# A change to a kernel

A Trainium2 kernel in raw Bass. Each change is traced through the code before it is run; then its result is given, and at the end why.

## The inputs

From the reference program:

~~~python
kernel_name = 'mk_seq_preln_d2_jaxref_r8_2a11ef'
~~~

The reference program's inputs, by name, type and shape:

~~~text
L0_attn_x: float32 [1, 1024, 256]
L0_attn_Wq: float32 [256, 256]
L0_attn_bq: float32 [256]
L0_attn_Wk: float32 [256, 256]
L0_attn_bk: float32 [256]
L0_attn_Wv: float32 [256, 256]
L0_attn_bv: float32 [256]
L0_attn_Wo: float32 [256, 256]
L0_attn_bo: float32 [256]
L0_ffn_wq_gate: int32 [704, 256]
L0_ffn_s_gate: float32 [704]
L0_ffn_wq_up: int32 [704, 256]
L0_ffn_s_up: float32 [704]
L0_ffn_wq_down: int32 [256, 704]
L0_ffn_s_down: float32 [256]
L1_attn_Wq: float32 [256, 256]
L1_attn_Wk: float32 [256, 256]
L1_attn_Wv: float32 [256, 256]
L1_attn_Wo: float32 [256, 256]
L1_ffn_gate_w: float32 [256, 768]
L1_ffn_up_w: float32 [256, 768]
L1_ffn_down_w: float32 [768, 256]
L1_ffn_gate_scale: float32 [768]
L1_ffn_up_scale: float32 [768]
L1_ffn_down_scale: float32 [256]
~~~

## The kernel

This version passes the check below. Parts that the changes do not touch are left out, as marked.

~~~python
from contextlib import ExitStack
import numpy as np
import concourse.bass as bass
from concourse import mybir
P = 128
T, C = 1024, 256
NH, HD = 16, 16
HID0, HID1 = 704, 768
NT = T // P
CH = 512
NC = T // CH
CJ = C // P
G = 4
NG = NH // G
TPC = CH // P
LAYERS = 2
HT = 6
NEG = -3.0e38
EPS = 1e-5
ZERO_POINT = 128.0
SCALE = float(HD) ** -0.5
F32, BF16, FP16, I32 = mybir.dt.float32, mybir.dt.bfloat16, mybir.dt.float16, mybir.dt.int32
ALU = mybir.AluOpType
ACT = mybir.ActivationFunctionType
AX_X = mybir.AxisListType.X
Q_PARTS = (0, 0, 0, 1, 1, 2)
K_PARTS = (2, 0, 1, 0, 1, 0)
QK_ROWS = len(Q_PARTS) * HD
ALIBI_ROWS = (3, 0)
MAX_ROWS = 2
K_MAX = [QK_ROWS + a for a in ALIBI_ROWS]
K_EXP = [k + MAX_ROWS for k in K_MAX]
def qk_job(n):
    return n // 2 % CJ, n // (2 * CJ), n % 2
N_QK = CJ * NC * 2
def hid_rows(layer, ht):
    return min(P, (HID0, HID1)[layer] - ht * P)
def ring_a_jobs():
    jobs = []
    for L in range(LAYERS):
# ... lines 41 to 46 left out
        gates = [("gate", L, c, ht) for c in range(NC) for ht in range(HT)]
        turns = [("ffnT", L, t) for t in range(NT)] if L == 0 else []
        jobs += turns[0:TPC] + gates[0:1] + turns[TPC:] + gates[1:]
    return jobs
def ring_b_jobs():
    jobs = []
    for L in range(LAYERS):
# ... lines 54 to 61 left out
        ups = [("up", L, c, ht) for c in range(NC) for ht in range(HT)]
        turns = [("ffnT", L, t) for t in range(NT)] if L == 1 else []
        jobs += turns[0:TPC] + ups[0:1] + turns[TPC:] + ups[1:]
        jobs += [("down", L, t) for t in range(NT)]
    return jobs
A_AT = {job: n for n, job in enumerate(ring_a_jobs())}
B_AT = {job: n for n, job in enumerate(ring_b_jobs())}
def max_items(c):
    items = []
    if c > 0:
        items += [(qt, 0, (h,), 0, CH * c) for qt in range(TPC) for h in range(G)]
    for qt in reversed(range(TPC)):
        keys = P * (qt + 1)
        per = CH // keys
        items += [(qt, 1, tuple(range(h, h + per)), CH * c, keys) for h in range(0, G, per)]
    return items
CGS = [(0, 0), (1, 0), (2, 0), (0, 1), (1, 1), (2, 1), (3, 1), (3, 0)]
N_CG = len(CGS)
M_BANKS = 3
T_LAG = 2
TURN_AHEAD = 5
FIRST_HALF_AFTER = 5
QK_FIRST = 2
V_FIRST = (5, 2)
FIRST_TURN_AHEAD = 7
W1_AFTER = 4
FIRST_MAX_BEFORE = 6
PV_LAG = 1
W8_DOWN_AT = 3
def attention_order():
    entries = []
    waiting = []
    for cg in range(N_CG):
        for n, it in enumerate(max_items(CGS[cg][1])):
            entries.append(("max", cg, it))
            if waiting and n == T_LAG:
                entries.append(("turn", waiting.pop()))
        waiting.append(cg)
    entries.append(("turn", waiting.pop()))
    order, done = [], 0
    def upto(n):
        nonlocal done
        while done < min(n, len(entries)):
            order.append(entries[done])
            done += 1
    turned = {e[1]: n + 1 for n, e in enumerate(entries) if e[0] == "turn"}
    def wide(s):
        cg, kt = exp_steps()[s]
        return (CH - max(kt * P - CGS[cg][1] * CH, 0)) / CH
    at, needed = 0.0, []
    for s, (cg, kt) in enumerate(exp_steps()):
        if kt == 0:
            needed.append((at, turned[cg] + (TURN_AHEAD if cg else FIRST_TURN_AHEAD)))
        at += wide(s)
    def pace(w):
        here = max(y for x, y in needed if x <= w)
        for x0, y0 in needed:
            for x1, y1 in needed:
                if x0 <= w < x1:
                    here = max(here, y0 + (y1 - y0) * (w - x0) / (x1 - x0))
        return int(here)
    at = 0.0
    for s in range(len(exp_steps())):
        upto(pace(at))
        order.append(("exp", s, 0))
# ... lines 127 to 131 left out
        at += wide(s)
    upto(len(entries))
    for s in range(len(exp_steps()) - PV_LAG, len(exp_steps())):
        order.append(("pv", s))
    return order
def exp_steps():
    return [(cg, kt) for cg in range(N_CG) for kt in range(TPC * (CGS[cg][1] + 1))]
STEPS = exp_steps()
ORDER = attention_order()
N_MAX = sum(e[0] in ("max", "turn") for e in ORDER)
LAST_STEP = {cg: max(s for s, x in enumerate(STEPS) if x[0] == cg) for cg in range(N_CG)}
def step_span(s):
    cg, kt = STEPS[s]
    g, c = CGS[cg]
    return g, c, kt, max(kt * P - c * CH, 0), kt * P >= c * CH
STEEP = [h for h in range(NH) if (P - 1) * 2.0 ** (-0.5 * (h + 1)) > 80.0]
TRI = [s for s in range(len(STEPS)) if step_span(s)[4]]
TRI_AT = {s: n for n, s in enumerate(TRI)}
N_TRI = len(TRI)
def alibi_tail():
# ... lines 152 to 154 left out
    bias = slopes[:, None] * (np.arange(T, dtype=np.float32) - np.float32(T - 1))[None, :]
    rest = bias.astype(np.float32) / np.float32(SCALE)
    rows = []
    for _ in range(3):
        part = rest.astype(bf16)
        rows.append(part)
        rest = rest - part.astype(np.float32)
    rows += [np.ones((NH, T), bf16)] * (MAX_ROWS + ALIBI_ROWS[0])
    return np.stack(rows)
def two_layer_kernel(nc, a, out, tail):
    with ExitStack() as ctx:
        def sb(name, shape, dt):
            return ctx.enter_context(nc.sbuf_tensor(name, shape, dt))
        def sem(name):
            return ctx.enter_context(nc.semaphore(name))
        ps = ctx.enter_context(nc.psum_tensor("ps", [P, 8, CH], F32))
# ... lines 171 to 173 left out
        xhl = xnT[:, :, :].bitcast(FP16).rearrange("p j (s t) -> p j s t", s=2)
        parts = sb("parts", [P, 4, 3, CH], BF16)
        rest = sb("rest", [P, 2, CH], F32)
        qS = sb("qS", [P, NC, NH, CH], BF16)
        kS = sb("kS", [P, NH, T], BF16)
        v1 = sb("v1", [P, NT, NH, 2 * HD], F32)
        prob = sb("prob", [P, 3, G, CH], F32)
        oT = sb("oT", [P, NG, T], F32)
        onT = sb("onT", [P, 2, CJ, P], F32)
        rec = sb("rec", [P, 2, NH], F32)
        mx = sb("mx", [P, 2, TPC, G, 2], F32)
        mm = sb("mm", [P, 2, TPC * G], F32)
        mneg = sb("mneg", [P, 2, 2, G, TPC], BF16)
        mT = sb("mT", [2 * G * TPC, 2, P], BF16)
        w0 = sb("w0", [P, 4, CJ, C], F32)
        w1r = oT[:, :, :].rearrange("p g t -> p (g t)")[:, 0:4 * CJ * C].rearrange(
            "p (m j i) -> p m j i", m=4, j=CJ)
        w1T = sb("w1T", [P, 4, CJ, C], F32)
        bqk = sb("bqk", [P, 2, CJ], F32)
        bv = sb("bv", [P, CJ], F32)
        bo = sb("bo", [P, C], F32)
        flat = prob[:, :, :, :].rearrange("p r g q -> p (r g q)")
        after_lead = 2 * HT * C + CJ * HID0
        slot_words = 3 * CH // 2
        in_xn = xn[:, :, :].rearrange("p t i -> p (t i)")
        def half_words(words):
            return words.bitcast(BF16).rearrange("p (r q) -> p r q", r=3)
        part_slots = [parts[:, n] for n in range(4)]
        part_slots += [half_words(flat[:, after_lead + n * slot_words:after_lead + (n + 1) * slot_words]) for n in range(2)]
        part_slots += [half_words(in_xn[:, n * slot_words:(n + 1) * slot_words]) for n in range(2)]
        g0 = flat[:, 0:2 * HT * C].rearrange("p (m k i) -> p m k i", m=2, k=HT)
        d0 = flat[:, 2 * HT * C:2 * HT * C + CJ * HID0].rearrange("p (j i) -> p j i", j=CJ)
        s0 = sb("s0", [P, 2, HT], F32)
        sd0 = sb("sd0", [P, CJ], F32)
        gu0T = sb("gu0T", [P, 2, CJ, HID0], F32)
        d0T = sb("d0T", [P, HT, C], F32)
        w8 = oT[:, :, :].rearrange("p g t -> p (g t)")[:, 0:CJ * HID1]
        w8m = oT[:, :, :].rearrange("p g t -> p (g t)")[:, CJ * HID1:2 * CJ * HID1]
        w8_down = [parts[:, 2 * n:2 * n + 2].rearrange("p n r q -> p (n r q)").bitcast(F32) for n in range(2)]
        gu1 = sb("gu1", [P, 2, CJ, HID1], FP16)
        w0p = gu1[:, :, :, :].rearrange("p m j i -> p (m j i)").bitcast(F32)[:, 0:2 * CJ * C].rearrange(
            "p (m j i) -> p m j i", m=2, j=CJ)
        d1 = w0[:, :, :, :].rearrange("p m j i -> p (m j i)").bitcast(BF16)[:, 0:HT * C].rearrange("p (k i) -> p k i", k=HT)
        s1 = sb("s1", [P, 2, HT], F32)
        sd1 = sb("sd1", [P, C], F32)
        stats = sb("stats", [P, NT, 6], F32)
        mv = sb("mv", [P, NT, 2], F32)
        ve = sb("ve", [P, NT], F32)
        rstd = sb("rstd", [P, NT], F32)
        nhalf = sb("nhalf", [P, NT], F32)
        warm = sb("warm", [P, 1], F32)
        ident = sb("ident", [P, P], F32)
        identb = sb("identb", [P, P], BF16)
        mask_q = sb("mask_q", [P, P], BF16)
        mask_k = sb("mask_k", [P, P], BF16)
        q_flat = qS[:, :, :, :].rearrange("p c h t -> p (c h t)")
        fT = q_flat.bitcast(F32)[:, 0:HT * T].rearrange("p (k t) -> p k t", k=HT)
        f3 = [q_flat[:, n * HT * T:(n + 1) * HT * T].rearrange("p (k t) -> p k t", k=HT) for n in range(2)] + [kS[:, 0:HT]]
        f_whole, f_rest = prob[:, :, 0], prob[:, :, 1]
        y = prob[:, :, 2, 0:C]
        sg = rest
        x_in = [sem(f"x_in{h}") for h in range(2)]
        w0_in, wvo_in = sem("w0_in"), sem("wvo_in")
        w0_turned = sem("w0_turned")
        b0_in, bvo_in = sem("b0_in"), sem("bvo_in")
        w1_in = sem("w1_in")
        ffn0_in = sem("ffn0_in")
        ffn1s_in = sem("ffn1s_in")
        w8_in = sem("w8_in")
        tail_in = sem("tail_in")
        a_full, a_free = sem("a_full"), sem("a_free")
        b_full, b_free = sem("b_full"), sem("b_free")
        s_full, s_free = sem("s_full"), sem("s_free")
        m_full, m_free = sem("m_full"), sem("m_free")
        tri_done = sem("tri_done")
        pv_done, o_taken = sem("pv_done"), sem("o_taken")
        consts, consts_step = sem("consts"), sem("consts_step")
        stats_done, rstd_done, xn_done = sem("stats_done"), sem("rstd_done"), sem("xn_done")
        rstd_step = sem("rstd_step")
        dve_step = sem("dve_step")
        hi_done, mid_done, lo_done = sem("hi_done"), sem("mid_done"), sem("lo_done")
        stacked = [sem(f"stacked{n}") for n in range(N_QK)]
        mneg_done, mT_done = sem("mneg_done"), sem("mT_done")
        m_stacked = [sem(f"m_stacked{k}") for k in range(2)]
        ones_k = sem("ones_k")
        ffn0_w = sem("ffn0_w")
        w8_exp, w8_round = sem("w8_exp"), sem("w8_round")
        bo_done = sem("bo_done")
        x_biased = sem("x_biased")
        f_done = sem("f_done")
        fx_hi = sem("fx_hi")
        f_hi, f_left, f_mid, f_lo = sem("f_hi"), sem("f_left"), sem("f_mid"), sem("f_lo")
        y_done = sem("y_done")
        x_final = sem("x_final")
        stored = sem("stored")
        ctx.enter_context(nc.allow_non_contiguous_dma(reason="biases and scales, a few elements per partition"))
        block = ctx.enter_context(nc.Block())
        N_STEP = len(STEPS)
        def attn_w(L, m):
            if L == 0:
                return w0p[:, m] if m < 2 else w0[:, m]
            return w1T[:, m]
        def by_dim(row):
            return row.rearrange("p (m h d) -> p m d h", m=CJ, d=HD)
        def dim_first(row):
            return row.rearrange("p (m d h) -> p m d h", m=CJ, d=HD)
        @block.sync
        def _(sp):
# ... lines 282 to 299 left out
            sp.dma_start(bo[:], a["L0_attn_bo"].unsqueeze(0).to_broadcast([P, C])).then_inc(bvo_in, 16)
            def spread(L, k):
                mt, c, w = qk_job(k)
                heads = slice(mt * NH // CJ, (mt + 1) * NH // CJ)
                for part, done in enumerate((hi_done, mid_done, lo_done)):
                    sp.wait_ge(done, L * N_QK + k + 1)
                    for r, stands in enumerate((Q_PARTS, K_PARTS)[w]):
                        if stands == part:
                            rows = slice(r, QK_ROWS, len(Q_PARTS))
                            dst = qS[rows, c, heads, :] if w == 0 else kS[rows, heads, c * CH:(c + 1) * CH]
                            sp.dma_start(dst, part_slots[k][:, part]).then_inc(stacked[k], 16)
            def spread_max(L, cg):
                g, c = CGS[cg]
                sp.wait_ge(mT_done, L * N_CG + cg + 1)
                sp.dma_start(qS[K_MAX[L]:K_EXP[L], c, g * G:(g + 1) * G, :], mT[:, cg % 2, :]).then_inc(m_stacked[cg % 2], 16)
            for L in range(LAYERS):
                for k in range(N_QK):
                    if (L, k) == (0, W1_AFTER):
                        for m, n in enumerate(("Wq", "Wk", "Wv", "Wo")):
                            sp.dma_start(w1r[:, m], a[f"L1_attn_{n}"].rearrange("(j p) i -> p j i", p=P)).then_inc(w1_in, 16)
                    if k == FIRST_MAX_BEFORE:
                        spread_max(L, 0)
                    spread(L, k)
                for cg in range(1, N_CG):
                    spread_max(L, cg)
                if L == 0:
                    sp.wait_ge(pv_done, N_STEP)
                    sp.dma_start(kS[K_MAX[1]:K_EXP[1], :, :], tail[ALIBI_ROWS[0]:ALIBI_ROWS[0] + MAX_ROWS]).then_inc(ones_k, 16)
            yout = out.rearrange("o (t p) c -> p (o t) c", p=P)
            for t in range(NT):
                sp.wait_ge(x_final, t + 1)
                sp.dma_start(yout[:, t, :], x[:, t, :]).then_inc(stored, 16)
            sp.wait_ge(stored, 16 * NT)
        @block.gpsimd
        def _(pool):
            k = [0]
            def chain(ins):
                ins.then_inc(consts_step, 1)
                k[0] += 1
                pool.wait_ge(consts_step, k[0])
            nc.gpsimd.memset(v1[:, :, :, HD:2 * HD], 1.0)
            nc.gpsimd.memset(nhalf[:], -0.5)
            nc.gpsimd.memset(ident[:], 0.0)
            nc.gpsimd.memset(identb[:], 0.0)
            nc.gpsimd.memset(mask_q[:], 0.0)
            chain(nc.gpsimd.memset(mask_k[:], 0.0))
            for m in (ident, identb):
                nc.gpsimd.affine_select(out=m[:], in_=m[:], compare_op=ALU.not_equal, fill=1.0, base=0,
                                        pattern=[[-1, P]], channel_multiplier=1)
            nc.gpsimd.affine_select(out=mask_q[:], in_=mask_q[:], compare_op=ALU.is_ge, fill=NEG, base=0,
                                    pattern=[[-1, P]], channel_multiplier=1)
            nc.gpsimd.affine_select(out=mask_k[:], in_=mask_k[:], compare_op=ALU.is_ge, fill=NEG, base=0,
                                    pattern=[[1, P]], channel_multiplier=-1).then_inc(consts, 1)
            def round_columns(w, top, dst, cols):
                chain(nc.gpsimd.tensor_scalar(top[:, cols], top[:, cols], 2.0 ** -6, 1.5 * 2.0 ** 20, ALU.max, ALU.mult))
                chain(nc.gpsimd.tensor_tensor(w[:, cols], w[:, cols], top[:, cols], ALU.add))
                chain(nc.gpsimd.tensor_tensor(w[:, cols], w[:, cols], top[:, cols], ALU.subtract))
                chain(nc.gpsimd.tensor_scalar(top[:, cols], w[:, cols], 0.55 * 2.0 ** 120, 0.0, ALU.mult, ALU.mult))
                return nc.gpsimd.tensor_tensor(dst[:, cols], w[:, cols], top[:, cols], ALU.add)
            def round_down(quarter):
                if quarter == 0:
                    pool.wait_ge(w8_exp, 3)
                wide = HT * C // NG
                ins = round_columns(w8_down[0], w8_down[1], d1[:, :, :].rearrange("p k i -> p (k i)"),
                                    slice(quarter * wide, (quarter + 1) * wide))
                if quarter == NG - 1:
                    ins.then_inc(w8_round, 1)
            def cut_triangles(L):
                for s in TRI:
                    g, c, kt, off, _ = step_span(s)
                    if L == 1 and c == NC - 1 and off == 0:
                        round_down(g)
                    n = L * N_STEP + s
                    for pair in range(G // 2):
                        pool.wait_ge(s_free, 2 * n + pair + 1)
                        square = prob[:, n % 3, 2 * pair:2 * pair + 2, off:off + P]
                        nc.gpsimd.affine_select(out=square, in_=square, compare_op=ALU.is_ge, fill=0.0, base=0,
                                                pattern=[[0, 2], [1, P]], channel_multiplier=-1).then_inc(tri_done, 1)
            def rstd_of(n):
                half = slice(4 * (n % 2), 4 * (n % 2) + 4)
                pool.wait_ge(stats_done, n + 1)
                nc.gpsimd.tensor_scalar(ve[:, half], mv[:, half, 1], EPS, None, ALU.add).then_inc(rstd_step, 1)
                pool.wait_ge(rstd_step, n + 1)
                nc.gpsimd.tensor_tensor(rstd[:, half], ve[:, half], nhalf[:, half], ALU.pow).then_inc(rstd_done, 1)
            rstd_of(0)
            rstd_of(1)
            pool.wait_ge(rstd_done, 2)
            pool.wait_ge(ffn0_in, 16 * 10)
            for m in range(2):
                for ht in range(HT):
                    r = hid_rows(0, ht)
                    w = g0[0:r, m, ht]
                    if m * HT + ht and (r < P or ht == 0):
                        pool.wait_ge(ffn0_w, m * HT + ht)
                    nc.gpsimd.tensor_scalar(w, w.bitcast(I32), -ZERO_POINT, s0[0:r, m, ht:ht + 1], ALU.add, ALU.mult).then_inc(ffn0_w, 1)
            pool.wait_ge(ffn0_w, 2 * HT)
            for j in range(CJ):
                nc.gpsimd.tensor_scalar(d0[:, j], d0[:, j].bitcast(I32), -ZERO_POINT, sd0[:, j:j + 1], ALU.add, ALU.mult).then_inc(ffn0_w, 1)
            for m, n in enumerate(("gate", "up")):
                pool.dma_start(s1[:, m], a[f"L1_ffn_{n}_scale"].rearrange("(k p) -> p k", p=P)).then_inc(ffn1s_in, 16)
# ... lines 400 to 402 left out
            for t in range(NT):
                nc.gpsimd.tensor_tensor(x[:, t], x[:, t], bo[:], ALU.add).then_inc(x_biased, 1)
            cut_triangles(0)
            rstd_of(2)
# ... lines 407 to 421 left out
            for n in range(4):
                pool.wait_ge(stacked[n], 16 * len(Q_PARTS) * 2)
            pool.dma_start(w8_down[0].rearrange("p (j i) -> p j i", j=HT), w8_src[2]).then_inc(w8_in, 16)
            cut_triangles(1)
            rstd_of(6)
            rstd_of(7)
            for n in range(NC * HT):
                span = slice(n // HT * CH, (n // HT + 1) * CH)
                pool.wait_ge(f_left, n + 1)
                pool.wait_ge(f_mid, n + 1)
                nc.gpsimd.tensor_tensor(f3[2][:, n % HT, span], f_rest[:, n % 3], f3[1][:, n % HT, span], ALU.subtract).then_inc(f_lo, 1)
        @block.tensor
        def _(pe):
            def take_a(job):
                n = A_AT[job]
                if n >= 4:
                    pe.wait_ge(a_free, n - 3)
                return ps[:, n % 4]
            def take_b(job):
                n = B_AT[job]
                if n >= 4:
                    pe.wait_ge(b_free, n - 3)
                return ps[:, 4 + n % 4]
            def projection_v(L, t):
                bank = take_a(("v", L, t))
                for j in range(CJ):
                    mmi = nc.tensor.matmul(bank[:, 0:C], xnT[:, j, t * P:(t + 1) * P], attn_w(L, 2)[:, j, :],
                                           start=j == 0, stop=j == CJ - 1)
                mmi.then_inc(a_full, 1)
            def ln_transposes(job, ln, half, L, take, full):
                for t in range(TPC * half, TPC * (half + 1)):
                    bank = take((job, L, t))
                    pe.wait_ge(xn_done, ln * NT + t + 1)
                    for j in range(CJ):
                        mmi = nc.tensor.transpose(bank[:, j * P:(j + 1) * P], xn[:, t, j * P:(j + 1) * P], ident[:])
                    mmi.then_inc(full, 1)
            def turn_w1(m):
                bank = take_a(("w1T", m))
                if m == 0:
                    pe.wait_ge(w1_in, 16 * 4)
                for jo in range(CJ):
                    for ji in range(CJ):
                        mmi = nc.tensor.transpose(bank[:, ji * C + jo * P:ji * C + (jo + 1) * P],
                                                  w1r[:, m, jo, ji * P:(ji + 1) * P], ident[:])
                mmi.then_inc(a_full, 1)
            def turn_gate_up(m, k):
                bank = take_a((("gateT", "upT")[m], k))
                pe.wait_ge(ffn0_w, m * HT + 2 * k + 2)
                for i in range(2):
                    r = hid_rows(0, 2 * k + i)
                    for j in range(CJ):
                        mmi = nc.tensor.transpose(bank[:, j * C + i * P:j * C + i * P + r],
                                                  g0[0:r, m, 2 * k + i, j * P:(j + 1) * P], ident[0:r, 0:r])
                mmi.then_inc(a_full, 1)
            def turn_down(k):
                bank = take_a(("downT", k))
                pe.wait_ge(ffn0_w, 2 * HT + CJ)
                for i in range(2):
                    r = hid_rows(0, 2 * k + i)
                    for j in range(CJ):
                        mmi = nc.tensor.transpose(bank[0:r, i * C + j * P:i * C + (j + 1) * P],
                                                  d0[:, j, (2 * k + i) * P:(2 * k + i) * P + r], ident[:])
                mmi.then_inc(a_full, 1)
            def side_job(L, n):
                if n < NT:
                    projection_v(L, n)
                elif L == 0 and n < NT + HT:
                    turn_gate_up((n - NT) // (HT // 2), (n - NT) % (HT // 2))
                elif L == 0 and n < NT + HT + HT // 2:
                    turn_down(n - NT - HT)
                elif L == 0 and n < NT + HT + HT // 2 + 4:
                    turn_w1(n - NT - HT - HT // 2)
            def max_scores(L, n, cg, item):
                g, c = CGS[cg]
                qt, part, heads, key0, keys = item
                bank = ps[:, 4 + n % M_BANKS]
                for i, h in enumerate(heads):
                    span = bank[:, i * keys:(i + 1) * keys]
                    mmi = nc.tensor.matmul(span, qS[0:K_MAX[L], c, g * G + h, qt * P:(qt + 1) * P],
                                           kS[0:K_MAX[L], g * G + h, key0:key0 + keys], start=True, stop=part == 0)
                    if part == 1:
                        mmi = nc.tensor.matmul(span[:, keys - P:keys], identb[:], mask_q[:], start=False, stop=True)
                mmi.then_inc(m_full, 1)
            def exp_scores(L, s, pair):
# ... lines 506 to 509 left out
                for i in range(2):
                    h = g * G + 2 * pair + i
                    bank = ps[:, 2 * (n % 2) + i]
                    masked = diagonal and L == 0 and h in STEEP
                    mmi = nc.tensor.matmul(bank[:, off:CH], kS[0:K_EXP[L], h, kt * P:(kt + 1) * P],
                                           qS[0:K_EXP[L], c, h, off:CH], start=True, stop=not masked)
                    if masked:
                        mmi = nc.tensor.matmul(bank[:, off:off + P], identb[:], mask_k[:], start=False, stop=True)
                mmi.then_inc(s_full, 1)
            def times_v(L, s):
# ... lines 520 to 522 left out
                if diagonal:
                    pe.wait_ge(tri_done, 2 * (L * N_TRI + TRI_AT[s] + 1))
                else:
                    pe.wait_ge(s_free, 2 * (n + 1))
                if kt == 0 and L * N_CG + cg >= 1:
                    pe.wait_ge(o_taken, L * N_CG + cg)
                bank = ps[:, 7]
                for h in range(G):
                    mmi = nc.tensor.matmul(bank[32 * h:32 * h + 32, off:CH], v1[:, kt, g * G + h, :],
                                           prob[:, n % 3, h, off:CH], start=kt == 0, stop=s == LAST_STEP[cg])
                mmi.then_inc(pv_done, 1)
            def attention(L):
                m_n = L * N_MAX
                pe.wait_ge(b_free, B_AT["on", L, 0])
                side = V_FIRST[L]
                ready = set()
                for n_entry, entry in enumerate(ORDER):
                    if entry[0] == "max":
                        _, cg, item = entry
                        g, c = CGS[cg]
                        for n in range(N_QK):
                            mt, nc_, _w = qk_job(n)
                            if mt == g * CJ // NG and nc_ <= c and n not in ready:
                                pe.wait_ge(stacked[n], 16 * len(Q_PARTS) * (L + 1))
                                ready.add(n)
                        if m_n - L * N_MAX >= M_BANKS or L:
                            pe.wait_ge(m_free, m_n - M_BANKS + 1)
                        max_scores(L, m_n, cg, item)
                        m_n += 1
                        if ("exp", 0, 0) in ORDER[n_entry:]:
                            side_job(L, side)
                            side += 1
                    elif entry[0] == "turn":
                        cg = entry[1]
                        pe.wait_ge(m_free, m_n - M_BANKS + 1)
                        pe.wait_ge(mneg_done, L * N_CG + cg + 1)
                        nc.tensor.transpose(ps[0:2 * G * TPC, 4 + m_n % M_BANKS, 0:P // 2].bitcast(BF16),
                                            mneg[:, cg % 2].rearrange("p s h t -> p (s h t)"), identb[:]).then_inc(m_full, 1)
                        m_n += 1
                    elif entry[0] == "exp":
                        cg, kt = STEPS[entry[1]]
                        if entry[1:] == (0, 0):
                            pe.wait_ge(a_free, A_AT["onT", L, 0])
                        if kt == 0 and entry[2] == 0:
                            pe.wait_ge(m_stacked[cg % 2], 16 * (L * N_CG // 2 + cg // 2 + 1))
                        exp_scores(L, entry[1], entry[2])
                    else:
                        times_v(L, entry[1])
            def out_projection(L):
                pe.wait_ge(m_free, (L + 1) * N_MAX)
                pe.wait_ge(o_taken, (L + 1) * N_CG)
                pe.wait_ge(s_free, 2 * (L + 1) * N_STEP)
# ... lines 575 to 592 left out
            def ffn(L):
# ... lines 594 to 619 left out
                for t in range(NT):
# ... lines 621 to 627 left out
                    else:
                        if t == 0:
                            pe.wait_ge(w8_round, 3)
                        for s, done in enumerate((f_hi, f_mid, f_lo)):
                            pe.wait_ge(done, (t // TPC + 1) * HT)
                            for ht in range(HT):
                                mmi = nc.tensor.matmul(bank[:, 0:C], f3[s][:, ht, t * P:(t + 1) * P], d1[:, ht, :],
                                                       start=s + ht == 0, stop=s == 2 and ht == HT - 1)
                    mmi.then_inc(b_full, 1)
            pe.wait_ge(consts, 1)
            for L in range(LAYERS):
# ... lines 639 to 641 left out
                for n in range(N_QK):
# ... lines 643 to 647 left out
                    for j in range(CJ):
                        mmi = nc.tensor.matmul(bank[:, :], attn_w(L, w)[:, j, mt * P:(mt + 1) * P],
                                               xnT[:, j, c * CH:(c + 1) * CH], start=j == 0, stop=j == CJ - 1)
                    mmi.then_inc(b_full, 1)
                if L == 0:
# ... lines 653 to 661 left out
                if L == 0:
                    pe.wait_ge(consts, 1)
                    pe.wait_ge(tail_in, 16 * 2)
                else:
                    pe.wait_ge(ones_k, 16)
                attention(L)
# ... lines 668 to 670 left out
        def _(act):
# ... lines 672 to 676 left out
            def bank_a(job):
                n = A_AT[job]
                act.wait_ge(a_full, n + 1)
                return ps[:, n % 4]
            def drain_transposed(job, L, tiles=range(NT)):
                for t in tiles:
                    bank = bank_a((job, L, t))
                    nc.scalar.copy(xnT[:, :, t * P:(t + 1) * P], bank[:, 0:C].rearrange("p (j t) -> p j t", j=CJ)).then_inc(a_free, 1)
            def qk_parts(L):
                def middle(m):
                    act.wait_ge(b_free, B_AT["qk", L, m] + 1)
                    nc.scalar.copy(part_slots[m][:, 1], rest[:, m % 2]).then_inc(mid_done, 1)
                for n in range(N_QK + 1):
                    if n == QK_FIRST:
                        middle(n - 1)
                        drain_transposed("xnT", L, range(TPC, NT))
                    if n < N_QK:
# ... lines 694 to 696 left out
                        if L:
                            act.wait_ge(stacked[n], 16 * len(Q_PARTS) * L)
                        bias = bqk[:, w, mt:mt + 1] if L == 0 else 0.0
                        nc.scalar.activation(part_slots[n][:, 0], ps[:, 4 + job % 4], ACT.Identity, bias=bias).then_inc(hi_done, 1)
                    if n >= 1 and n != QK_FIRST:
                        middle(n - 1)
            act.wait_ge(w0_in, 16 * 2)
# ... lines 704 to 706 left out
            for L in range(LAYERS):
# ... lines 708 to 716 left out
                if L == 0:
# ... lines 718 to 723 left out
                    for k in range(HT // 2):
                        bank = bank_a(("downT", k))
                        r = hid_rows(0, 2 * k + 1)
                        if r == P:
                            nc.scalar.copy(d0T[:, 2 * k:2 * k + 2].rearrange("p k o -> p (k o)"), bank).then_inc(a_free, 1)
                        else:
                            nc.scalar.copy(d0T[:, 2 * k], bank[:, 0:C])
                            nc.scalar.copy(d0T[0:r, 2 * k + 1], bank[0:r, C:2 * C]).then_inc(a_free, 1)
                    for m in range(4):
                        bank = bank_a(("w1T", m))
                        if m < 2:
                            for j in range(CJ):
                                ins = nc.scalar.copy(dim_first(w1T[:, m, j]), by_dim(bank[:, j * C:(j + 1) * C]))
                            ins.then_inc(a_free, 1)
                        else:
                            nc.scalar.copy(w1T[:, m].rearrange("p j o -> p (j o)"), bank).then_inc(a_free, 1)
                nc.scalar.activation(warm[:], nhalf[:, 0:1], ACT.Exp)
                def take_o(s):
                    cg = STEPS[s][0]
                    if s == LAST_STEP[cg]:
                        if L == 1 and cg == 0:
                            act.wait_ge(w8_round, 2)
                        act.wait_ge(pv_done, L * N_STEP + s + 1)
                        g, c = CGS[cg]
                        nc.scalar.copy(oT[:, g, c * CH:(c + 1) * CH], ps[:, 7]).then_inc(o_taken, 1)
                for s in range(N_STEP):
                    off = step_span(s)[3]
# ... lines 751 to 753 left out
                    if s == 2:
                        for k in (4, 5):
                            act.wait_ge(stacked[k], 16 * len(Q_PARTS) * (L + 1))
                    for pair in range(G // 2):
                        m = 2 * n + pair
                        act.wait_ge(s_full, m + 1)
                        nc.scalar.activation(prob[:, n % 3, 2 * pair:2 * pair + 2, off:CH],
                                             ps[:, 2 * (m % 2):2 * (m % 2) + 2, off:CH], ACT.Exp, scale=SCALE).then_inc(s_free, 1)
                    if s >= PV_LAG:
                        take_o(s - PV_LAG)
# ... lines 764 to 771 left out
                def transposed_half(half):
                    tiles = range(TPC * half, TPC * (half + 1))
                    if L == 0:
                        drain_transposed("ffnT", L, tiles)
                        return
                    for t in tiles:
                        job = B_AT["ffnT", L, t]
                        act.wait_ge(b_full, job + 1)
                        nc.scalar.copy(xhl[:, :, 0, t * P:(t + 1) * P],
                                       ps[:, 4 + job % 4, 0:C].rearrange("p (j t) -> p j t", j=CJ)).then_inc(fx_hi, 1)
                def hidden_hi(n):
                    if n >= 0:
                        act.wait_ge(f_done, NC * HT + n + 1)
                        nc.scalar.copy(f3[0][:, n % HT, n // HT * CH:(n // HT + 1) * CH], f_whole[:, n % 3]).then_inc(f_hi, 1)
                def hidden_mid(n):
                    if n >= 0:
                        act.wait_ge(f_left, n + 1)
                        nc.scalar.copy(f3[1][:, n % HT, n // HT * CH:(n // HT + 1) * CH], f_rest[:, n % 3]).then_inc(f_mid, 1)
                transposed_half(0)
                if L == 1:
                    act.wait_ge(ffn1s_in, 16 * 3)
                for c in range(NC):
                    for ht in range(HT):
# ... lines 795 to 799 left out
                        if n >= 2:
                            act.wait_ge(f_done, n - 1)
                        scale = 1.0 if L == 0 else s1[:, 0, ht:ht + 1]
                        nc.scalar.activation(sg[0:r, n % 2], bank[0:r], ACT.Silu, scale=scale).then_inc(a_free, 1)
                        if L == 1:
                            hidden_hi(c * HT + ht - 1)
                            hidden_mid(c * HT + ht - 2)
                if L == 1:
                    hidden_hi(NC * HT - 1)
                    hidden_mid(NC * HT - 2)
                    hidden_mid(NC * HT - 1)
        @block.vector
        def _(dve):
            k = [0]
            def chain(ins):
                ins.then_inc(dve_step, 1)
                k[0] += 1
            def settle():
                dve.wait_ge(dve_step, k[0])
            def bank_b(job):
                n = B_AT[job]
                dve.wait_ge(b_full, n + 1)
                return ps[:, 4 + n % 4]
            def ln_stats(t):
                chain(nc.vector.bn_stats(stats[:, t], x[:, t]))
                settle()
                ins = nc.vector.bn_aggr(mv[:, t], stats[:, t])
                if t % 4 == 3:
                    ins.then_inc(stats_done, 1)
            def ln_normalise(ln, half):
                dve.wait_ge(rstd_done, 2 * ln + half + 1)
                dve.wait_ge(stats_done, 2 * ln + half + 1)
                for t in range(TPC * half, TPC * (half + 1)):
                    nc.vector.tensor_scalar(xn[:, t], x[:, t], mv[:, t, 0:1], rstd[:, t:t + 1],
                                            ALU.subtract, ALU.mult).then_inc(xn_done, 1)
            def round_w8(n):
                dve.wait_ge(w8_in, 16 * (n + 1))
                if n:
                    dve.wait_ge(w8_round, n)
                w, top = (w8, w8m) if n < 2 else w8_down
                nc.vector.tensor_scalar(top.bitcast(I32), w.bitcast(I32), 0x7F800000, None, ALU.bitwise_and).then_inc(w8_exp, 1)
            def add_to_x(job, L, t):
                bank = bank_b((job, L, t))
                ins = nc.vector.tensor_tensor(x[:, t], bank[:, 0:C], x[:, t], ALU.add)
                return ins
            def attention(L):
                m_n = L * N_MAX
                left = {}
                for entry in ORDER:
                    if entry[0] == "max":
                        _, cg, (qt, part, heads, key0, keys) = entry
                        slot = cg % 2
                        dve.wait_ge(m_full, m_n + 1)
                        src = ps[:, 4 + m_n % M_BANKS, 0:len(heads) * keys].rearrange("p (h k) -> p h k", h=len(heads))
                        ins = nc.vector.tensor_reduce(mx[:, slot, qt, heads[0]:heads[-1] + 1, part], src, AX_X, ALU.max)
                        ins.then_inc(m_free, 1)
                        m_n += 1
                        left[cg] = left.get(cg, len(max_items(CGS[cg][1]))) - 1
                        if left[cg] == 0:
                            negate_max(L, cg, m_n)
                    elif entry[0] == "turn":
                        n = L * N_CG + entry[1]
                        if (L, entry[1]) == (1, W8_DOWN_AT):
                            round_w8(2)
                        dve.wait_ge(m_full, m_n + 1)
                        if n >= 2:
                            dve.wait_ge(m_stacked[n % 2], 16 * (n // 2))
                        nc.vector.tensor_copy(mT[:, entry[1] % 2], ps[0:2 * G * TPC, 4 + m_n % M_BANKS, 0:P // 2].bitcast(BF16)).then_inc(mT_done, 1)
                        dve.wait_ge(mT_done, n + 1)
                        nc.vector.engine_nop().then_inc(m_free, 1)
                        m_n += 1
            def negate_max(L, cg, m_n):
                slot = cg % 2
                dve.wait_ge(m_free, m_n)
                both = mx[:, slot].rearrange("p t h s -> p (t h) s")
                if CGS[cg][1]:
                    chain(nc.vector.tensor_tensor(mm[:, slot], both[:, :, 0], both[:, :, 1], ALU.max))
                    settle()
                    top = mm[:, slot].rearrange("p (t h) -> p h t", h=G)
                else:
                    top = both[:, :, 1].rearrange("p (t h) -> p h t", h=G)
                chain(nc.vector.tensor_scalar(mneg[:, slot, 0], top, -1.0, None, ALU.mult))
                settle()
                nc.vector.scalar_tensor_tensor(mneg[:, slot, 1], top, -1.0, mneg[:, slot, 0],
                                               ALU.mult, ALU.subtract).then_inc(mneg_done, 1)
            dve.wait_ge(x_in[0], 16)
            for t in range(0, TPC):
                ln_stats(t)
            dve.wait_ge(x_in[1], 16)
            ln_stats(TPC)
            ln_stats(TPC + 1)
            ln_normalise(0, 0)
            for t in range(TPC + 2, NT):
                ln_stats(t)
            for L in range(LAYERS):
                if L == 0:
                    ln_normalise(0, 1)
                    dve.wait_ge(b0_in, 16 * 2 * CJ)
                for n in range(N_QK + 1):
                    if n < N_QK:
# ... lines 900 to 902 left out
                        if L * N_QK + n >= 2:
                            dve.wait_ge(lo_done, L * N_QK + n - 1)
                        bias = bqk[:, w, mt:mt + 1] if L == 0 else 0.0
                        nc.vector.scalar_tensor_tensor(rest[:, n % 2], bank, bias, part_slots[n][:, 0],
                                                       ALU.add, ALU.subtract).then_inc(b_free, 1)
                    if n >= 1:
                        m = n - 1
                        dve.wait_ge(mid_done, L * N_QK + m + 1)
                        nc.vector.tensor_tensor(part_slots[m][:, 2], rest[:, m % 2], part_slots[m][:, 1], ALU.subtract).then_inc(lo_done, 1)
                if L == 0:
                    bank = bank_b(("bias",))
                    dve.wait_ge(bvo_in, 16 * 2)
                    nc.vector.tensor_tensor(bo[:], bank[:, 0:C], bo[:], ALU.add).then_inc(bo_done, 1)
                    dve.wait_ge(bo_done, 1)
                    nc.vector.engine_nop().then_inc(b_free, 1)
                attention(L)
                if L == 0:
                    dve.wait_ge(x_biased, NT)
                for t in range(NT + 2):
                    if t < NT:
                        bank = bank_b(("on", L, t)).rearrange("p (h d) -> p h d", h=NH)
                        chain(nc.vector.reciprocal(rec[:, t % 2].unsqueeze(2), bank[:, :, HD:HD + 1]))
                        settle()
                        nc.vector.tensor_tensor(xn[:, t].rearrange("p (h d) -> p h d", h=NH), bank[:, :, 0:HD],
                                                rec[:, t % 2].unsqueeze(2).to_broadcast([P, NH, HD]), ALU.mult).then_inc(b_free, 1)
                    if t >= 2:
# ... lines 929 to 933 left out
                def transposed_half(half):
                    for t in range(TPC * half, TPC * (half + 1)):
                        bank = bank_b(("ffnT", L, t))[:, 0:C].rearrange("p (j t) -> p j t", j=CJ)
                        dve.wait_ge(fx_hi, t + 1)
                        nc.vector.tensor_tensor(xhl[:, :, 1, t * P:(t + 1) * P], bank, xhl[:, :, 0, t * P:(t + 1) * P],
                                                ALU.subtract).then_inc(b_free, 1)
                def hidden_left(n):
                    if n >= 0:
                        dve.wait_ge(f_hi, n + 1)
                        if n >= 3:
                            dve.wait_ge(f_lo, n - 2)
                        nc.vector.tensor_tensor(f_rest[:, n % 3], f_whole[:, n % 3], f3[0][:, n % HT, n // HT * CH:(n // HT + 1) * CH],
                                                ALU.subtract).then_inc(f_left, 1)
                if L == 1:
                    transposed_half(0)
                ln_normalise(2 * L + 1, 1)
                for c in range(NC):
                    for ht in range(HT):
                        if L == 0 and ht == 2:
                            round_w8(c)
                        if L == 1 and (c, ht) == (0, 1):
                            transposed_half(1)
                        r = hid_rows(L, ht)
# ... lines 957 to 959 left out
                        if L == 0:
                            ins = nc.vector.tensor_tensor(fT[0:r, ht, c * CH:(c + 1) * CH], bank[0:r], sg[0:r, n % 2], ALU.mult)
                        else:
                            k1 = n - NC * HT
                            if k1 >= 3:
                                dve.wait_ge(f_hi, k1 - 2)
                                dve.wait_ge(f_left, k1 - 2)
                            ins = nc.vector.scalar_tensor_tensor(f_whole[:, k1 % 3], bank[0:r], s1[:, 1, ht:ht + 1], sg[:, n % 2],
                                                                 ALU.mult, ALU.mult)
                        ins.then_inc(f_done, 1)
                        dve.wait_ge(f_done, n + 1)
                        nc.vector.engine_nop().then_inc(b_free, 1)
                        if L == 1:
                            hidden_left(k1 - 1)
                if L == 1:
                    hidden_left(NC * HT - 1)
                for t in range(NT):
                    if L == 0:
# ... lines 978 to 982 left out
                        if t == NT - 1:
                            ln_normalise(2, 1)
                    else:
                        bank = bank_b(("down", L, t))
                        nc.vector.tensor_tensor(y[:, t % 3], bank[:, 0:C], sd1[:], ALU.mult).then_inc(y_done, 1)
                        dve.wait_ge(y_done, t + 1)
                        nc.vector.tensor_tensor(x[:, t], y[:, t % 3], x[:, t], ALU.add).then_inc(x_final, 1)
                        if t < NT - 4:
                            nc.vector.engine_nop().then_inc(b_free, 1)
_INS = ["L0_attn_x", "L0_attn_Wq", "L0_attn_bq", "L0_attn_Wk", "L0_attn_bk", "L0_attn_Wv", "L0_attn_bv", "L0_attn_Wo",
        "L0_attn_bo", "L0_ffn_wq_gate", "L0_ffn_s_gate", "L0_ffn_wq_up", "L0_ffn_s_up", "L0_ffn_wq_down",
        "L0_ffn_s_down", "L1_attn_Wq", "L1_attn_Wk", "L1_attn_Wv", "L1_attn_Wo", "L1_ffn_gate_w", "L1_ffn_up_w",
        "L1_ffn_down_w", "L1_ffn_gate_scale", "L1_ffn_up_scale", "L1_ffn_down_scale"]
def kernel(**inputs):
# ... lines 997 to 1000 left out
    for name in _INS:
        arr = np.ascontiguousarray(inputs[name])
        arrays[f"in_{name}"] = arr
        aps[name] = nc.dram_tensor(f"in_{name}", arr.shape, mybir.dt.from_np(arr.dtype), kind="ExternalInput").ap()
    arrays["alibi_tail"] = alibi_tail()
    tail = nc.dram_tensor("alibi_tail", arrays["alibi_tail"].shape, BF16, kind="ExternalInput").ap()
    out = nc.dram_tensor("out", (1, T, C), F32, kind="ExternalOutput").ap()
# ... lines 1008 to 1011 left out
~~~

## The check

Each version is built for the chip and then run in the instruction-level simulator with its race detector on. The run must end, and the outputs must be finite and agree with the reference within bounds. A version can fail by a data race, a semaphore race, a deadlock, NaN or inf, wrong values, a read of memory that it has not written, or a refusal by the build. The simulator fills memory that was never written with NaN and refuses most reads of bytes that still belong to an earlier tile.

## Change 1, to the kernel above

~~~diff
--- before.py
+++ after.py
@@ -225,6 +225,8 @@
         ident = sb("ident", [P, P], F32)
         identb = sb("identb", [P, P], BF16)
         mask_q = sb("mask_q", [P, P], BF16)
+        junk = sb('junk', [P, 4], BF16)
+        wide_mask = sb('wide_mask', [P, CH], BF16)
         mask_k = sb("mask_k", [P, P], BF16)
         q_flat = qS[:, :, :, :].rearrange("p c h t -> p (c h t)")
         fT = q_flat.bitcast(F32)[:, 0:HT * T].rearrange("p (k t) -> p k t", k=HT)
@@ -342,6 +344,7 @@
             nc.gpsimd.memset(ident[:], 0.0)
             nc.gpsimd.memset(identb[:], 0.0)
             nc.gpsimd.memset(mask_q[:], 0.0)
+            nc.gpsimd.memset(wide_mask[:], 0.0)
             chain(nc.gpsimd.memset(mask_k[:], 0.0))
             for m in (ident, identb):
                 nc.gpsimd.affine_select(out=m[:], in_=m[:], compare_op=ALU.not_equal, fill=1.0, base=0,
@@ -851,7 +854,14 @@
                         slot = cg % 2
                         dve.wait_ge(m_full, m_n + 1)
                         src = ps[:, 4 + m_n % M_BANKS, 0:len(heads) * keys].rearrange("p (h k) -> p h k", h=len(heads))
-                        ins = nc.vector.tensor_reduce(mx[:, slot, qt, heads[0]:heads[-1] + 1, part], src, AX_X, ALU.max)
+                        if m_n >= 3:
+                            dve.wait_ge(m_free, m_n - 2)
+                        if part == 1 and len(heads) == 1:
+                            ins = nc.vector.tensor_tensor_reduce(
+                                ps[:, 4 + m_n % M_BANKS, 0:keys], ps[:, 4 + m_n % M_BANKS, 0:keys], wide_mask[:, CH - keys:CH], 1.0, NEG,
+                                ALU.add, ALU.max, mx[:, slot, qt, heads[0]:heads[0] + 1, part])
+                        else:
+                            ins = nc.vector.tensor_reduce(mx[:, slot, qt, heads[0]:heads[-1] + 1, part], src, AX_X, ALU.max)
                         ins.then_inc(m_free, 1)
                         m_n += 1
                         left[cg] = left.get(cg, len(max_items(CGS[cg][1]))) - 1
~~~

### Trace

1. Hunks in order.
   - SBUF gains `junk` [128, 4] BF16 (8 B per partition) and `wide_mask` [128, 512] BF16 (1024 B).
   - Pool gains `memset(wide_mask[:], 0.0)` between the memsets of `mask_q` and `mask_k`.
   - In the vector `attention`, a wait on `m_free` is added. For `part == 1` with one head, `tensor_tensor_reduce` replaces `tensor_reduce`; it reads and writes bank `4 + m_n % 3`, reads `wide_mask`, and writes one column of `mx`.

2. Space in bytes. The left-out lines 171-173 must hold `x`, `xn` and `xnT`; by their uses each is 8192.
   - These three with `parts` 12288, `rest` 4096, `qS` and `kS` 65536, `v1` 16384, `prob` 24576, `oT` 16384 give 163840.
   - `onT`, `rec`, `mx`, `mm`, `mneg`, `mT` add 3200: 167040.
   - `w0` and `w1T` add 16384, `bqk`, `bv`, `bo` 1048, `s0` and `sd0` 56, `gu0T` 11264, `d0T` 6144, `gu1` 6144: 208080.
   - `s1`, `sd1`, the statistics, `warm`, `ident`, `identb` and the masks add 2708: 210788.
   - The new 1032 give 211820. The Trainium skill puts the usable space at about 208 KiB, or 212992. Rounding small tensors up to 32 B costs about 150 more, which still fits.

3. Which items take the new branch? `per = CH // keys`: keys 128 gives 4 heads, 256 gives 2, 384 gives 1, 512 gives 1. So only qt 2 and 3 with part 1 do. Operands are [128, 384] or [128, 512]; the mask slice is `128:512` or `0:512`, in bounds. The accumulator `mx[:, slot, qt, h:h+1, 1]` is [128, 1].

4. Is the operand placement legal? One tensor input is in PSUM and one in SBUF, both from partition 0. The Trainium skill's PSUM page allows VectorE one PSUM tensor input and requires 4-byte writes; the output is F32. The in-place output equals its input element by element, with no shifted overlap. `tensor_tensor_reduce` and its argument order are not shown elsewhere in the code; the positions read naturally as out, in0, in1, scale, initial value, two ops, accumulator. That remains the unproved point.

5. Values. Could a zero mask lose the causal triangle? The PE still runs `nc.tensor.matmul(span[:, keys - P:keys], identb[:], mask_q[:], start=False, stop=True)`, so masked scores already hold about -3e38. Adding 0 and scaling by 1.0 leave them as they are, and the maximum starts at NEG, below any real score. Each row has its diagonal key unmasked, so `mx` gets the same number as before and nothing overflows.

6. Who writes `wide_mask` before the first read? The memset precedes that of `mask_k`, and the last affine_select carries `then_inc(consts, 1)`. The skill describes each Q7 core as strict FIFO, each serving its own partitions, so completion of the later full-width instruction covers the earlier memset. PE runs `pe.wait_ge(consts, 1)` before any matmul, and DVE waits `m_full` from PE before reading. That chain orders the read. `junk` is never accessed.

7. Added wait `dve.wait_ge(m_free, m_n - 2)`: every max item and turn increments `m_free` once, all on DVE. At m_n = 3 it asks for 1, with 3 already issued. In a middle trip, m_n = 20 asks for 18 with 20 issued. At layer 1's first item it asks for N_MAX - 2 while N_MAX were issued. No deadlock, and only one engine increments.

8. Does the new write to PSUM race with the PE? Item n+3 uses the same bank, and PE first waits `m_free` for n+1, an increment carried by the reduce itself on completion. At the end of the layer, `pe.wait_ge(m_free, (L + 1) * N_MAX)` precedes reuse of banks 4 to 6. The next matmul there has `start=True`, so the DVE-written data is overwritten; a turn's transpose also overwrites. `times_v` uses bank 7 and the exp scores use banks 0 to 3.

9. `mx` consumption: `negate_max` starts with `dve.wait_ge(m_free, m_n)`, which covers every reduction of its group, the accumulator results among them if the increment fires on the completed instruction. Slot reuse comes two groups later, behind chained and settled DVE work. The partly left-out `attention_order` affects only the order of entries; the pairing above holds for any order shared through ORDER.

10. Weighing: the riskiest new access is the in-place PSUM write with its accumulator column. It is closed by the `m_free` waits in PE and in `negate_max`. The residual risk is a builder refusal of the new instruction, for which no printed line speaks. A pass is forecast.

Verdict before the run: it passes the check (chance of passing: 70 in 100).

### Result

The version passed the check.

## Why change 1 passed

A near version failed with a data race:

~~~text
RaceCondition: Single-core race (core 0)
WRITE(junk) without proper synchronization with prior op WRITE(junk) which is DVE instruction #43, but this WRITE is only synchronized with DVE instructions through #42.
Prior Instruction I-4777 : DVE TENSOR_TENSOR_REDUCE_ADD_MAX wait:S[m_full]>=1 out=[dt.bfloat16@junk_set:[[512, 128], [1, 512]], dt.float32@mx_set+25:[[64, 128], [2, 1]]] in=[dt.float32@ps_set+2048:[[4096, 128], [1, 512]], dt.float32@rest_set:[[1024, 128], [1, 512]], -300000000000000000000000000000000000000, 1] isa_opcode=174 verify=True op_name=TENSOR_TENSOR_REDUCE_ADD_MAX rd1_en=True subdim=0 shape=CustomDveShape.TTSS imm2=0.0 row=1 perf_max=0 stateful=False 
[cut]
~~~

From that version to this one:

~~~diff
--- before.py
+++ after.py
@@ -226,6 +226,6 @@
         identb = sb("identb", [P, P], BF16)
         mask_q = sb("mask_q", [P, P], BF16)
-        junk = sb('junk', [P, CH], BF16)
-        wide_mask = rest[:, 0]
+        junk = sb('junk', [P, 4], BF16)
+        wide_mask = sb('wide_mask', [P, CH], BF16)
         mask_k = sb("mask_k", [P, P], BF16)
         q_flat = qS[:, :, :, :].rearrange("p c h t -> p (c h t)")
@@ -345,4 +345,5 @@
             nc.gpsimd.memset(identb[:], 0.0)
             nc.gpsimd.memset(mask_q[:], 0.0)
+            nc.gpsimd.memset(wide_mask[:], 0.0)
             chain(nc.gpsimd.memset(mask_k[:], 0.0))
             for m in (ident, identb):
@@ -854,7 +855,9 @@
                         dve.wait_ge(m_full, m_n + 1)
                         src = ps[:, 4 + m_n % M_BANKS, 0:len(heads) * keys].rearrange("p (h k) -> p h k", h=len(heads))
+                        if m_n >= 3:
+                            dve.wait_ge(m_free, m_n - 2)
                         if part == 1 and len(heads) == 1:
                             ins = nc.vector.tensor_tensor_reduce(
-                                junk[:, 0:keys], ps[:, 4 + m_n % M_BANKS, 0:keys], wide_mask[:, CH - keys:CH], 1.0, NEG,
+                                ps[:, 4 + m_n % M_BANKS, 0:keys], ps[:, 4 + m_n % M_BANKS, 0:keys], wide_mask[:, CH - keys:CH], 1.0, NEG,
                                 ALU.add, ALU.max, mx[:, slot, qt, heads[0]:heads[0] + 1, part])
                         else:
~~~

The easiest place to break was one destination rewritten by successive `tensor_tensor_reduce` instructions. In the near version all wrote `junk[:, 0:keys]`. The message's prior instruction waits `m_full>=1`, reads `ps_set+2048` (bank 4) and writes `mx_set+25`, so it is item 0: `qt` 3, head 0, 512 keys. The later write is likely item 1 (the message is cut). PE fills the first three banks without an `m_free` wait in layer 0, so `m_full` for item 1 says nothing about DVE's item 0. The message states the deciding rule: a write must be synchronized with the prior write, and DVE program order did not count.

Now the output is `ps[:, 4 + m_n % M_BANKS, 0:keys]`. Consecutive items have different banks; a bank returns three entries later. There `dve.wait_ge(m_free, m_n - 2)` asks for entries 0 to `m_n - 3`, exactly through the bank's last user. PE waits for the same count, `m_n - M_BANKS + 1`, before refilling the bank, and DVE then waits `m_full`, so the order also follows through PE. The accumulator columns of `mx` differ per item, and `negate_max` waits `m_free` for all of them.

On a chip. No chip run of this version is shown, and a pass in the simulator leaves that open.

The trace in hindsight. Steps 8 and 10 decided it: the output sits in a bank that PE refills only after `m_free`. Step 7 tested the added wait for deadlock and did not ask what it orders: DVE's write after DVE's write, the near version's fault.

Step 9 holds where it says slot reuse is "behind chained and settled DVE work": that work is the next group's `negate_max`. The last `scalar_tensor_tensor` carries `mneg_done`, with no `settle()` right after it; for the groups with c = 0 it reads `mx` itself. PE's `mneg_done` wait at the turn, then `m_full`, also orders the reuse.

The byte sum in step 2 recounts to 211820, but rests on left-out lines for three tensors and a guess about rounding. The result settles the fit and the instruction's operand order, for the builder and simulator.

To carry over. When a reduction gains a full-width output, check that each rewrite of that destination waits on the earlier write's completion, even on the same engine. Here rotating banks with an `m_free` wait provide it; one shared scratch tile did not.
